# A change to a kernel

A Trainium2 kernel in raw Bass. Each change is traced through the code before it is run; then its result is given, and at the end why.

## The inputs

From the reference program:

~~~python
kernel_name = 'mk_prb_d2_jaxref_r4_23fa80'
~~~

The reference program's inputs, by name, type and shape:

~~~text
L0_attn_x: float32 [4, 1024, 256]
L0_attn_w_qkv: float32 [768, 256]
L0_attn_w_out: float32 [256, 256]
L0_ffn_norm1_w: float32 [256]
L0_ffn_norm2_w: float32 [256]
L0_ffn_Wq: float32 [256, 256]
L0_ffn_Wdkv: float32 [128, 256]
L0_ffn_Wuk: float32 [256, 128]
L0_ffn_Wuv: float32 [256, 128]
L0_ffn_Wo: float32 [256, 256]
L0_ffn_ln_g: float32 [128]
L0_ffn_ln_b: float32 [128]
L0_ffn_gate_w: float32 [4, 256]
L0_ffn_gate_b: float32 [4]
L0_ffn_W1: float32 [4, 1024, 256]
L0_ffn_b1: float32 [4, 1024]
L0_ffn_W2: float32 [4, 256, 1024]
L0_ffn_b2: float32 [4, 256]
L1_attn_A_log: float32 [256, 16]
L1_attn_W_x: float32 [96, 256]
L1_attn_W_dt: float32 [256, 64]
L1_attn_b_dt: float32 [256]
L1_attn_D_param: float32 [256]
L1_ffn_gate_w: float32 [8, 256]
L1_ffn_gate_b: float32 [8]
L1_ffn_w1: float32 [8, 256, 1024]
L1_ffn_b1: float32 [8, 1024]
L1_ffn_w2: float32 [8, 1024, 256]
L1_ffn_b2: float32 [8, 256]
~~~

## The kernel

This version passes the check below. Parts that the changes do not touch are left out, as marked.

~~~python
import math
from contextlib import ExitStack
import numpy as np
import concourse.bass as bass
from concourse import mybir
F32 = mybir.dt.float32
BF16 = mybir.dt.bfloat16
I32 = mybir.dt.int32
U32 = mybir.dt.uint32
ALU = mybir.AluOpType
ACT = mybir.ActivationFunctionType
AX = mybir.AxisListType
# ... lines 13 to 63 left out
def project_phase(nc, T):
    with ExitStack() as ctx:
# ... lines 66 to 111 left out
        dkv_mm, lat_ev, latn_ready, latT_ready = sem("dkv"), sem("lat_ev"), sem("latn"), sem("latT")
        v_mm, v_ev, ones = sem("v_mm"), sem("v_ev"), sem("ones")
        v_stored = [sem("v_stored0"), sem("v_stored1")]
        var_ready, root_ready, lvar_ready, lroot_ready = sem("var"), sem("root"), sem("lvar"), sem("lroot")
        block = ctx.enter_context(nc.Block())
        NCONST = 11
        PAIRS = 8
        @block.sync
        def _(sp):
# ... lines 121 to 126 left out
            def turn(b, last):
                for h in range(2):
# ... lines 129 to 133 left out
                    for s in range(PAIRS):
                        k, p = PAIRS * n + s, s % 2
# ... lines 136 to 145 left out
                        sp.wait_ge(v_ev, 4 * n + 2 * at + 3)
                        for hg in range(HG):
                            sp.dma_start(
                                T["v_pad"][at * BATCH + b, hg, BLK * h:BLK * h + BLK, :].rearrange(
                                    "(j p) w -> p j w", p=P),
                                val[:, at, :, P * hg:P * hg + P]).then_inc(v_stored[at], 16)
            with sp.Fori(0, BATCH - 1) as b:
                turn(b, False)
            turn(BATCH - 1, True)
            for h in range(2):
                sp.wait_ge(xn_stored[h], 16 * (BATCH + 1))
            for at in range(2):
                sp.wait_ge(v_stored[at], 64 * (2 * BATCH + 1))
            for p in range(2):
                sp.wait_ge(stored[p], 32 * (4 * 2 * BATCH + 1))
        @block.vector
        def _(dve_e):
            v = nc.vector
            for credit, count in ((xn_stored[0], 16), (xn_stored[1], 16), (dkv_mm, 2), (latn_ready, 1), (latT_ready, 1), (v_ev, 1),
                                  (pair_rot, 4), (rotd, 2), (stored[0], 32), (stored[1], 32),
                                  (v_stored[0], 64), (v_stored[1], 64)):
                v.sem_inc(credit, count)
            def statistics(n, h, b):
                step = Steps(dve_e, front, n, 3)
                dve_e.wait_ge(x_in[h], 16 * (b + 1))
                for j in range(SUB):
                    ins = v.bn_stats(stats[:, j], x[:, h, j])
                step(ins)
                v.memset(spare[:], 0.0)
                for j in range(SUB):
                    ins = v.bn_aggr(mv[:, j], stats[:, j])
                step(ins)
                v.tensor_scalar(rs[:, 0], mv[:, :, 1], LN_EPS, None, ALU.add)
                v.tensor_scalar(rs[:, 1], mv[:, :, 1], 1.0 + RMS_EPS, LN_EPS * RMS_EPS, ALU.mult,
                                ALU.add).then_inc(var_ready, 1)
                return step
            def normalised(n, h, b, step):
                dve_e.wait_ge(root_ready, n + 1)
                step(v.reciprocal(rs[:, 0:2], rs[:, 2:4]))
                step.end()
                dve_e.wait_ge(xn_stored[h], 16 * (b + 1))
                dve_e.wait_ge(dkv_mm, n + 1)
                for j in range(SUB):
                    v.tensor_scalar(xn[:, h, j], x[:, h, j], mv[:, j, 0:1], rs[:, 0, j:j + 1],
                                    ALU.subtract, ALU.mult)
                for j in range(SUB):
                    ins = v.tensor_scalar(xr[:, h, j], x[:, h, j], mv[:, j, 0:1], rs[:, 1, j:j + 1],
                                          ALU.subtract, ALU.mult)
                ins.then_inc(normed, 1)
            def pair(n, h, s):
                k, p = PAIRS * n + s, s % 2
                at = BLK * h
                dve_e.wait_ge(pair_mm, k + 1)
                dve_e.wait_ge(rotd, k + 1)
                v.tensor_tensor(tc[:, p], pQ[:, s % 4], cos[:, at:at + BLK], ALU.mult)
                v.stream_shuffle(swapped[:, p], pQ[:, s % 4], [row ^ (HD // 2) for row in range(32)]
                                 ).then_inc(swap_done, 1)
                dve_e.wait_ge(swap_done, k + 1)
                v.tensor_tensor(ts[:, p], swapped[:, p], sin[:, at:at + BLK], ALU.mult).then_inc(pair_rot, 1)
            def latent_norm(n):
                step = Steps(dve_e, dve, n, 3)
                dve_e.wait_ge(lat_ev, n + 1)
                for j in range(SUB):
                    ins = v.bn_stats(lstats[:, j], lat[:, j])
                step(ins)
                v.memset(spare[:], 0.0)
                for j in range(SUB):
                    ins = v.bn_aggr(lmv[:, j], lstats[:, j])
                step(ins)
                v.tensor_scalar(lrs[:, 0], lmv[:, :, 1], LN_EPS, None, ALU.add).then_inc(lvar_ready, 1)
                dve_e.wait_ge(lroot_ready, n + 1)
                step(v.reciprocal(lrs[:, 0], lrs[:, 1]))
                step.end()
                for j in range(SUB):
                    ins = v.tensor_scalar(latn[:, j], lat[:, j], lmv[:, j, 0:1], lrs[:, 0, j:j + 1],
                                          ALU.subtract, ALU.mult)
                ins.then_inc(latn_ready, 1)
            def turn(b, last):
                for h in range(2):
                    n = 2 * b + h
# ... lines 226 to 239 stand in the diff
            normalised(0, 0, 0, step)
            dve_e.wait_ge(consts, 16 * NCONST)
            for kc in range(KC):
                v.tensor_scalar(m_q[:, kc], m_q[:, kc], norm1[:, kc:kc + 1], None, ALU.mult).then_inc(scaled, 1)
                v.tensor_scalar(m_dkv[:, kc], m_dkv[:, kc], norm1[:, kc:kc + 1], None,
                                ALU.mult).then_inc(scaled, 1)
            with dve_e.Fori(0, BATCH - 1) as b:
                turn(b, False)
            turn(BATCH - 1, True)
        @block.scalar
        def _(act):
            a = nc.scalar
            def root(n):
                act.wait_ge(var_ready, n + 1)
                a.activation(rs[:, 2:4], rs[:, 0:2], ACT.Sqrt).then_inc(root_ready, 1)
            def turned_rows_out(n, h, which):
                for q in which:
                    act.wait_ge(tps, 5 * n + q + 1)
                    a.activation((xnT, xrT)[q // 2][:, h, q % 2], pT[:, q % 2], ACT.Copy).then_inc(tev, 1)
            def latent(n):
                act.wait_ge(dkv_mm, n + 3)
                act.wait_ge(latn_ready, n + 1)
                a.activation(lat[:], pV[:, 0].rearrange("p (j l) -> p j l", j=SUB),
                             ACT.Copy).then_inc(lat_ev, 1)
            def split(n, s):
                k, p = PAIRS * n + s, s % 2
                act.wait_ge(rotd, k + 3)
                act.wait_ge(stored[p], 32 * (4 * n + s // 2 + 1))
                a.activation(parts[:, p, 0], rot[:, p], ACT.Copy).then_inc(hi_done, 1)
                act.wait_ge(rest_done, k + 1)
                a.activation(parts[:, p, 1], rest[:, p], ACT.Copy).then_inc(mid_done, 1)
            def values(n, at, half):
                act.wait_ge(v_mm, 4 * n + 2 * at + half + 1)
                if half == 0:
                    act.wait_ge(v_stored[at], 64 * (n + 1))
                for j in range(2):
                    ins = a.activation(
                        val[:, at, 2 * half + j].rearrange("p (h w) -> p h w", w=VW)[:, :, 0:HD],
                        pV[:, half, D * j:D * j + D].rearrange("p (h w) -> p h w", w=HD), ACT.Copy)
                ins.then_inc(v_ev, 1)
            def turn(b, last):
                for h in range(2):
                    n = 2 * b + h
                    more = not (last and h == 1)
                    latent(n)
# ... lines 285 to 299 stand in the diff
                    split(n, 4)
                    values(n, 1, 0)
                    if more:
                        turned_rows_out(n + 1, 1 - h, (2, 3))
                    split(n, 5)
                    values(n, 1, 1)
                    split(n, 6)
                    split(n, 7)
            root(0)
            turned_rows_out(0, 0, range(4))
            act.wait_ge(ones, 1)
            act.wait_ge(consts, 16 * NCONST)
            with act.Fori(0, BATCH - 1) as b:
                turn(b, False)
            turn(BATCH - 1, True)
        @block.gpsimd
        def _(pool):
            g = nc.gpsimd
            def turned(k, p):
                pool.wait_ge(pair_rot, k + 5)
                g.tensor_tensor(rot[:, p], tc[:, p], ts[:, p], ALU.add).then_inc(rotd, 1)
            def turn(b, last):
                for m in range(2 * PAIRS):
                    k, p = 2 * PAIRS * b + m, m % 2
                    pool.wait_ge(hi_done, k + 1)
                    g.tensor_tensor(rest[:, p], rot[:, p], parts[:, p, 0], ALU.subtract).then_inc(rest_done, 1)
                    if not (last and m == 2 * PAIRS - 1):
                        turned(k + 1, 1 - p)
                    pool.wait_ge(mid_done, k + 1)
                    g.tensor_tensor(parts[:, p, 2], rest[:, p], parts[:, p, 1],
                                    ALU.subtract).then_inc(lo_done, 1)
            turned(0, 0)
            with pool.Fori(0, BATCH - 1) as b:
                turn(b, False)
            turn(BATCH - 1, True)
        @block.tensor
        def _(pe):
            t = nc.tensor
            def turn_rows(n, h, which):
                pe.wait_ge(normed, n + 1)
                for q in which:
                    if q < 2:
                        pe.wait_ge(latT_ready, n + 1)
                    else:
                        pe.wait_ge(tev, 4 * n + q - 1)
                    src = xn if q < 2 else xr
                    for j in range(SUB):
                        ins = t.transpose(pT[:, q % 2, P * j:P * j + P],
                                          src[:, h, j, P * (q % 2):P * (q % 2) + P], ident[:])
                    ins.then_inc(tps, 1)
            def latent(n, h):
                pe.wait_ge(tev, 4 * n + 4)
                pe.wait_ge(v_ev, 4 * n + 1)
                for j in range(SUB):
                    for kc in range(KC):
                        ins = t.matmul(pV[:, 0, P * j:P * j + P], xrT[:, h, kc, P * j:P * j + P],
                                       m_dkv[:, kc], start=kc == 0, stop=kc == KC - 1)
                ins.then_inc(dkv_mm, 1)
            def pair(n, h, s):
                k, c = PAIRS * n + s, s % 4
                pe.wait_ge(pair_rot, k + 1)
                if s < 4:
                    ops = [(w_qk[:, kc, c], xnT[:, h, kc]) for kc in range(KC)]
                elif s < 6:
                    ops = [(m_q[:, kc, c], xrT[:, h, kc]) for kc in range(KC)]
                else:
                    ops = [(m_k[:, c - 2], latT[:])]
                for m, (w, r) in enumerate(ops):
                    ins = t.matmul(pQ[:, s % 4], w, r, start=m == 0, stop=m == len(ops) - 1)
                ins.then_inc(pair_mm, 1)
            def values(n, h, at, half):
                if half == 0 and at == 0:
                    pe.wait_ge(lat_ev, n + 1)
                else:
                    pe.wait_ge(v_ev, 4 * n + 2 * at + half)
                for j in range(2):
                    jj = 2 * half + j
                    if at == 0:
                        for kc in range(KC):
                            ins = t.matmul(pV[:, half, D * j:D * j + D],
                                           xnT[:, h, kc, P * jj:P * jj + P], w_v[:, kc],
                                           start=kc == 0, stop=kc == KC - 1)
                    else:
                        ins = t.matmul(pV[:, half, D * j:D * j + D], latT[:, P * jj:P * jj + P],
                                       m_v[:], start=True, stop=True)
                ins.then_inc(v_mm, 1)
            def turn(b, last):
                for h in range(2):
                    n = 2 * b + h
# ... lines 389 to 400 stand in the diff
                    if more:
                        turn_rows(n + 1, 1 - h, (0, 1))
                    values(n, h, 1, 0)
                    pair(n, h, 5)
                    if more:
                        turn_rows(n + 1, 1 - h, (2, 3))
                    values(n, h, 1, 1)
                    pair(n, h, 6)
                    pair(n, h, 7)
                    if more:
                        latent(n + 1, 1 - h)
            pe.wait_ge(consts, 16 * NCONST)
            turn_rows(0, 0, range(4))
            pe.wait_ge(scaled, 2 * KC)
            latent(0, 0)
            with pe.Fori(0, BATCH - 1) as b:
                turn(b, False)
            turn(BATCH - 1, True)
def attention_phase(nc, T):
    with ExitStack() as ctx:
        sb = lambda n, s, d=F32: ctx.enter_context(nc.sbuf_tensor("at_" + n, s, d))
        ps = lambda n, s, d=F32: ctx.enter_context(nc.psum_tensor("at_" + n, s, d))
        sem = ctx.enter_context(Semaphores(nc, "at_"))
        NBUF = 4
        AHEAD = 2
        masks_in = sb("masks_in", [P, 3, P])
        masks = sb("masks", [P, 3, P], BF16)
        ident, mask_q, mask_k = masks[:, 0], masks[:, 1], masks[:, 2]
        qs = sb("qs", [SROWS + MROWS, NBUF, HPG, SEQ], BF16)
        ks = sb("ks", [SROWS + MROWS, NBUF, HPG, SEQ], BF16)
        vs = sb("vs", [P, NBUF, NQT, HPG * VW])
        mp = sb("mp", [P, 2, HPG * NQT])
        mx = sb("mx", [P, HPG * NQT])
        mm = sb("mm", [P, MROWS, HPG * NQT], BF16)
        mt = sb("mt", [MROWS * HPG * NQT, P], BF16)
        w = sb("w", [P, 2, HPG, SEQ])
        zero = sb("zero", [P, SUB * D])
        outg = sb("outg", [P, 2, SEQ])
        pS = ps("pS", [P, 2, BLK])
        pW = ps("pW", [P, 2, SEQ])
        pO = ps("pO", [P, SEQ])
        consts, ones = sem("consts"), sem("ones")
        loaded = [sem(f"loaded{u}") for u in range(NBUF)]
        m_in = [sem(f"m_in{u}") for u in range(NBUF)]
        s_mm, s_red, mm_ready, mt_ready, m_out = (sem(n) for n in (
            "s_mm", "s_red", "mm_ready", "mt_ready", "m_out"))
        w_mm, exp_done, pv_mm, dve, out_ready = (sem(n) for n in ("w_mm", "exp", "pv_mm", "dve", "out_ready"))
        zeroed, cleared = sem("zeroed"), sem("cleared")
        out_stored = [sem("out_stored0"), sem("out_stored1")]
        block = ctx.enter_context(nc.Block())
        PIECES = [(h, qt, c) for h in range(HPG) for qt in range(NQT) for c in range((qt + 4) // 4)]
        SPREAD = 1.15
        COLUMNS = HPG * (2 * P * NQT * (NQT + 1) // 2 + P * NQT)
        NP = len(PIECES) + 2
        NW = NQT * HPG
        LOADS = 2 * len(SPLIT) + 1
        STORES = 2 * HPG
        TURNS = GROUPS // NBUF
        def groups(eng, body):
            with eng.Fori(0, TURNS - 1) as i:
                for u in range(NBUF):
                    body(NBUF * i + u, u, i, False)
            for u in range(NBUF):
                body(NBUF * (TURNS - 1) + u, u, TURNS - 1, True)
        @block.sync
        def _(sp):
            sp.dma_start(masks_in[:], T["masks"]).then_inc(consts, 16)
            parts = T["qk_parts"].rearrange("a g q p r t -> (a g) q p r t")
            vals = T["v_pad"].rearrange("a g t w -> (a g) t w")
            att = T["att"].rearrange("s c (x j d) t -> (s c x) j d t", j=HPG, d=HD)
            def load(g, u):
                for n, which in enumerate(SPLIT):
                    for side, dst in enumerate((qs, ks)):
                        sp.dma_start(dst[HD * n:HD * n + HD, u],
                                     parts[g, side, which[side]].rearrange("(h d) t -> d h t", d=HD)
                                     ).then_inc(loaded[u], 16)
                sp.dma_start(vs[:, u], vals[g].rearrange("(k p) w -> p k w", p=P)).then_inc(loaded[u], 16)
            def send_maxima(g, u):
                sp.wait_ge(mt_ready, g + 1)
                sp.dma_start(T["m_rows"][g].rearrange("m (a t) -> (m a) t", t=P), mt[:]).then_inc(m_out, 16)
                sp.wait_ge(m_out, 16 * (g + 2))
                sp.dma_start(qs[SROWS:SROWS + MROWS, u], T["m_rows"][g].rearrange("m (h t) -> m h t", h=HPG)
                             ).then_inc(m_in[u], 16)
            def send_out(g, u):
                sp.wait_ge(out_ready, g + 2)
# ... lines 486 to 564 left out
        def _(pe):
# ... lines 566 to 597 left out
            def values(g, u, kt, fill):
                pe.wait_ge(exp_done, NW * g + HPG * (kt + 1) + 2)
                if kt == 0:
                    pe.wait_ge(out_ready, g + 1)
                at = P * kt
                for lo, hi in ((at, BLK), (max(BLK, at), SEQ)):
                    if lo >= hi:
                        continue
                    for h in range(HPG):
                        ins = t.matmul(pO[VW * h:VW * h + VW, lo:hi], vs[:, u, kt, VW * h:VW * h + VW],
                                       w[:, kt % 2, h, lo - at:hi - at], start=kt == 0,
                                       stop=kt == (3 if hi == BLK else NQT - 1))
                    if hi < SEQ or lo >= hi:
                        fill(HPG * (hi - lo))
                ins.then_inc(pv_mm, 1)
                fill(HPG * (SEQ - max(BLK, at)))
# ... lines 614 to 618 left out
            def body(g, u, i, last):
# ... lines 620 to 630 left out
                for kt in range(NQT + 1):
# ... lines 632 to 634 left out
                    if kt > 0:
                        values(g, u, kt - 1, fill)
# ... lines 637 to 640 left out
def route_phase(nc, T, E, K, pre, send):
    NT = expert_tiles(E, K)
# ... lines 643 to 646 left out
        before = sb("before", [P, P])
# ... lines 648 to 873 left out
def experts_phase(nc, T, E, K, pre, func, weights):
    with ExitStack() as ctx:
        sem = ctx.enter_context(Semaphores(nc, f"{pre}ex_"))
        tiles = ExpertTiles(nc, ctx, sem, T, E, K, pre, weights, func)
        PAIRS = tiles.NT // 2
        block = ctx.enter_context(nc.Block())
        @block.sync
        def _(sp):
# ... lines 882 to 887 left out
            with sp.Fori(0, PAIRS - 1) as i:
                turn(i, False)
            turn(PAIRS - 1, True)
            tiles.stored(sp)
        @block.vector
        def _(dve_e):
# ... lines 894 to 904 left out
            with dve_e.Fori(0, PAIRS - 1) as i:
                turn(i, False)
            turn(PAIRS - 1, True)
        @block.scalar
        def _(act):
            with act.Fori(0, PAIRS) as i:
# ... lines 911 to 958 left out
def mix_phase(nc, T, second, experts):
    E, K, pre = (E1, K1, "b_") if second else (E0, K0, "a_")
    NBLK = TOK // BLK
    with ExitStack() as ctx:
# ... lines 963 to 1002 left out
        var_ready, root_ready, rows_ready = sem("var"), sem("root"), sem("rows")
# ... lines 1004 to 1016 left out
        def _(sp):
# ... lines 1018 to 1049 left out
            def body(n, u, i, more):
                if more and not second:
# ... lines 1052 to 1058 left out
                if second:
                    store_base(n, u)
                    if more:
# ... lines 1062 to 1080 left out
        def _(pool):
# ... lines 1082 to 1105 left out
            def body(n, u, i, more):
                if more:
                    normalise(n + 2, u, i + 1)
                if more or u == 0:
# ... lines 1110 to 1115 left out
        def _(dve_e):
# ... lines 1117 to 1191 left out
            def body(n, u, i, more):
                if more and not second:
                    normalise(n + 2, u, i + 1)
                if more or u == 0:
# ... lines 1196 to 1212 left out
        def _(act):
# ... lines 1214 to 1222 left out
            def root(n):
                act.wait_ge(var_ready, n + 1)
                a.activation(rs[:, 1], rs[:, 0], ACT.Sqrt).then_inc(root_ready, 1)
# ... lines 1226 to 1232 left out
            def body(n, u, i, more):
                if more or u == 0:
                    copies(n + 1, 1 - u, i + u, (0, 1))
                turned_out(n)
                if more or u == 0:
                    copies(n + 1, 1 - u, i + u, (2, 3))
                    root(n + 1)
            copies(0, 0, 0, range(SUB))
            root(0)
# ... lines 1242 to 1246 left out
        def _(pe):
# ... lines 1248 to 1278 left out
            def body(n, u, i, more):
                if more or u == 0:
                    products(n + 1, 1 - u, (0, 1))
                turn(n, u)
                if more or u == 0:
# ... lines 1284 to 1831 left out
~~~

## The check

Each version is built for the chip and then run in the instruction-level simulator with its race detector on. The run must end, and the outputs must be finite and agree with the reference within bounds. A version can fail by a data race, a semaphore race, a deadlock, NaN or inf, wrong values, a read of memory that it has not written, or a refusal by the build. The simulator fills memory that was never written with NaN and refuses most reads of bytes that still belong to an earlier tile.

## Change 1, to the kernel above

~~~diff
--- before.py
+++ after.py
@@ -226,14 +226,13 @@
                     more = not (last and h == 1)
                     pair(n, h, 0)
                     latent_norm(n)
-                    for s in (1, 2):
-                        pair(n, h, s)
+                    pair(n, h, 1)
                     if more:
                         step = statistics(n + 1, 1 - h, b + h)
-                    pair(n, h, 3)
+                    pair(n, h, 2)
                     if more:
                         normalised(n + 1, 1 - h, b + h, step)
-                    for s in range(4, PAIRS):
+                    for s in range(3, PAIRS):
                         pair(n, h, s)
             step = statistics(0, 0, 0)
             v.memset(val[:], 1.0).then_inc(ones, 1)
@@ -285,15 +284,15 @@
                     act.wait_ge(lvar_ready, n + 1)
                     a.activation(lrs[:, 1], lrs[:, 0], ACT.Sqrt).then_inc(lroot_ready, 1)
                     split(n, 0)
+                    values(n, 0, 0)
+                    split(n, 1)
                     act.wait_ge(tps, 5 * n + 5)
                     a.activation(latT[:], pT[:, 0], ACT.Identity, bias=lng[:, 1:2],
                                  scale=lng[:, 0:1]).then_inc(latT_ready, 1)
-                    split(n, 1)
-                    values(n, 0, 0)
+                    if more:
+                        root(n + 1)
                     split(n, 2)
                     values(n, 0, 1)
-                    if more:
-                        root(n + 1)
                     split(n, 3)
                     if more:
                         turned_rows_out(n + 1, 1 - h, (0, 1))
@@ -389,12 +388,12 @@
                     more = not (last and h == 1)
                     pair(n, h, 0)
                     pair(n, h, 1)
+                    values(n, h, 0, 0)
+                    pair(n, h, 2)
                     pe.wait_ge(latn_ready, n + 2)
                     for j in range(SUB):
                         ins = t.transpose(pT[:, 0, P * j:P * j + P], latn[:, j], ident[:])
                     ins.then_inc(tps, 1)
-                    values(n, h, 0, 0)
-                    pair(n, h, 2)
                     values(n, h, 0, 1)
                     pair(n, h, 3)
                     pair(n, h, 4)
~~~

### Trace

1. The diff, hunk by hunk.
- DVE `turn`: `statistics(n+1)` moves before `pair 2` and `normalised(n+1)` before `pair 3`. Touches `stats`, `mv`, `rs`, `xn`, `xr`, `var_ready`, `root_ready`, `normed`.
- ACT `turn`: `values(n,0,0)` moves ahead of `split 1` and of the `latT` activation; `root(n+1)` moves before `split 2`. Touches `val`, `pV`, `latT`, `v_ev`, `latT_ready`, `root_ready`.
- PE `turn`: `values(n,h,0,0)` and `pair 2` move ahead of the `latn` transpose. Touches `pV[:, 0]`, `pQ[:, 2]`, `pT[:, 0]`, `v_mm`, `pair_mm`, `tps`.

2. Can DVE's earlier `normalised` deadlock? It needs `root_ready >= n+2`. ACT's `root(n+1)` now follows split 0, values(0,0), split 1 and latT. Split 1 needs `rotd >= 8n+4` (credit 2), so Pool must turn pair 8n+1. DVE has done pair 1 by then, and Pool only needs the high part of split 0. latT needs the `latn` transpose. PE's `pair 2` before it needs `pair_rot >= 8n+3`; with credit 4 that is 8n-1 finished pairs, all from the preceding turn. `latn_ready >= n+2` with credit 1 is met by `latent_norm(n)`, earlier on DVE. No cycle in the printed lines. SP's loading lines are left out, so its `x_in` timing cannot be traced.

3. Are `rs`, `xn` and `xr` overwritten too soon? `statistics(n+1)` follows `normalised(n)`, which waited for `root_ready`. `dkv_mm >= n+2` with credit 2 means n finished latent products, so latent(n-1) is done, and PE transposes of the old half precede it. SP's reads are covered by `xn_stored[h]`. Closed.

4. PE `values(0,0)` writes `pV[:, 0]`, which held the latent product. It waits `lat_ev >= n+1`, incremented by ACT's copy into `lat`. `values(0,1)` waits `v_ev >= 4n+1`; credit 1 makes that 4n completed copies, so half 1 is free. `values(1,0)` waits `v_ev >= 4n+2`, meaning 4n+1 copies, so values(0,0) has left bank 0. For `pV`, every reuse is ordered.

5. Is `pT[:, 0]` free for the `latn` transpose? PE's `latent(n)` waited `tev >= 4n+4` in the preceding turn, or before the loop for n=0, so all four rows of n are evacuated. The tps count stays 5n+5, since rows of n+1 come later. Closed.

6. Who orders `latT` for its readers? The writer is ACT: `a.activation(latT[:], pT[:, 0], ...).then_inc(latT_ready, 1)`. The first reader is PE's `values(n,h,1,0)`, `t.matmul(..., latT[:, P * jj:P * jj + P], m_v[:], ...)`, whose only own wait is `v_ev >= 4n+2`.
Before the change ACT ran latT, split 1, values(0,0), so the (4n+1)-th copy came after latT on ACT's strict FIFO, and that wait covered latT. Now ACT runs split 0, values(0,0), split 1, latT. The same `v_ev` increment fires before latT is issued.

7. Does another PE wait cover it? For n=0 or a middle turn `more` is true, and `turn_rows(n+1, 1-h, (0,1))` runs before `values(1,0)`. It waits `latT_ready >= n+2`; minus credit 1 that is n+1 real writes, so latT of turn n is done. Ordinary turns are covered.

8. The last turn: `turn(BATCH - 1, True)`, h=1, n=2*BATCH-1, `more` false. PE runs pair 0, pair 1, values(0,0), pair 2, transpose, values(0,1), pair 3, pair 4, values(1,0). The `if more:` skips `turn_rows`, and with it the only `latT_ready` wait. The remaining waits after the transpose:
- `values(0,1)`: `v_ev >= 4n+1`, the preceding turn's copies.
- pair 3 and pair 4: `pair_rot >= 8n+4` and `>= 8n+5`, that is, at most pair 0 of this turn rotated.
- `values(1,0)`: `v_ev >= 4n+2`, met by ACT's values(0,0), before latT.

Could a transitive path help? Rotation of pair 0 on DVE depends on nothing after latT; the `latn` transpose is latT's source, not its result. PE's program order gives no wait on ACT. So the latT write and the values(1,0) read are unordered. PE may read the preceding turn's latent, or a mixture.

9. Later readers in that turn: `values(1,1)` waits `v_ev >= 4n+3`, which requires ACT's values(0,1), after latT; that one is ordered. The hole is exactly values(1,0) of the last turn. On timing, ACT must still pass split 1, which waits for Pool, before latT, while PE has only a few matmuls to issue, so the stale read is plausible as well.

10. Weighing: no deadlock was found in the printed lines; accumulation and bank reuse stay ordered. The missing order on `latT` in the final half-turn exists on every schedule, as no semaphore path joins the two accesses. The race detector should report it before any comparison of values, which could also be wrong. The forecast is a data race on `latT` between ACT's activation and PE's value matmul.

Verdict before the run: it fails with a data race (chance of passing: 4 in 100).

### Result

The version failed with a data race.

~~~text
RaceCondition: Single-core race (core 0)
WRITE(pj_latT) without proper synchronization with prior op READ(pj_latT) which is PE instruction #425, but this WRITE is only synchronized with PE instructions through #416.
Prior Instruction I-2060 :  PE Matmult wait:S[pj_v_ev]>=30 out=[dt.float32@pj_pV_set:[[1024, 128], [1, 256]]] in=[dt.float32@pj_m_v_set:[[256, 128], [1, 256]], dt.float32@pj_latT_set:[[512, 128], [1, 128]]] start_tensor_calc=True stop_tensor_calc=True tile_size=(128, 128) tile_position=(0, 0) 
Current Instruction I-1406 : ACT Activation wait:S[pj_tps]>=40 out=[dt.float32@pj_latT_set:[[512, 128], [1, 512]]] in=[dt.float32@pj_pT_set:[[1024, 128], [1, 512]], dt.float32@pj_lng_set+1:[[2, 128], [1, 1]], dt.float32@pj_lng_set:[[2, 128], [1, 1]], 0] func=ActivationFunctionType.Identity  update:S[pj_latT]++1
~~~

## Trying a fix

Step 8 found this. `S[pj_v_ev]>=30` is `4 * n + 2` and `S[pj_tps]>=40` is `5 * n + 5`, both at n=7, the last half-turn. PE's `values` needs its own `latT_ready >= n + 2` before `values(n, h, 1, 0)`, keeping ACT's new order.

~~~diff
--- before.py
+++ after.py
@@ -372,4 +372,6 @@
                 else:
                     pe.wait_ge(v_ev, 4 * n + 2 * at + half)
+                if half == 0 and at == 1:
+                    pe.wait_ge(latT_ready, n + 2)
                 for j in range(2):
                     jj = 2 * half + j
~~~

One credit and n+1 writes give `n + 2`, so the read follows this turn's `latT` write; `values(n, h, 1, 1)` and pairs 6 and 7 follow on PE. Ordinary turns already meet this count in `turn_rows`. In the last one, ACT reaches `latT` from products and the transpose that PE issued earlier, so no cycle shows. The remaining risk is a fault in the moved DVE or ACT work against left-out lines; it looks small. Chance of passing: 92 in 100.

The patched version passed the check.

The run confirms that the added `latT_ready` wait closes the reported race and brings no deadlock. The patched version was not run on a chip. The patch cures the fault and keeps the whole change. In turns with `more` true, `turn_rows` has already waited for the same count, so the new wait adds order in the last half-turn alone. It could equally stand in PE's `turn` for that half-turn, before `values(n, h, 1, 0)`.

## Why change 1 failed

The rule is in the code: of ACT's own work, `v_ev` covers only what ACT finished before its increment. The Trainium skill's overview, "Trainium Architecture — The Big Picture", says that engines synchronize only through semaphores. In the passing kernel ACT wrote `latT` before the copy that supplied the awaited count.

A chip would be harmed: the matmul can read the preceding half-turn's latent and give wrong values.

The trace in hindsight. Steps 6 to 8 decided it: the moved copy, the `latT_ready` wait that covers other turns, and its loss when `more` is false. The message shows the read ahead of the write, which step 8 held only as possible.

Step 8 has one false phrase: "PE's program order gives no wait on ACT". PE does wait on ACT through `v_ev >= 4n+2`; that count is just reached before `latT` is written.

Step 2 left SP's `x_in` loading open because those lines are left out. The patched version passed with the same reordering, so that doubt is settled for the simulator.

To carry over. When a change moves a write past a semaphore increment on its engine, list each reader that relied on that increment, and trace the last iteration separately where a wait inside `if more:` disappears.
